# A change to a kernel

A Trainium2 kernel in raw Bass. Each change is traced through the code before it is run; then its result is given, and at the end why.

## The inputs

The reference program's inputs, by name, type and shape:

~~~text
x: float32 [32, 32, 256]
ctx_512: float32 [32, 257, 128]
L0_xattn_Wq: float32 [256, 256]
L0_xattn_bq: float32 [256]
L0_xattn_Wk: float32 [128, 256]
L0_xattn_bk: float32 [256]
L0_xattn_Wv: float32 [128, 256]
L0_xattn_bv: float32 [256]
L0_xattn_Wo: float32 [256, 256]
L0_xattn_bo: float32 [256]
L0_attn_gain: float32 []
L0_attn_w_q: float32 [256, 256]
L0_attn_w_k: float32 [256, 256]
L0_attn_w_v: float32 [256, 256]
L0_attn_w_o: float32 [256, 256]
L0_ffn_gate_w: float32 [8, 256]
L0_ffn_beta: float32 [8]
L0_ffn_gate_proj_w: float32 [8, 256, 512]
L0_ffn_up_proj_w: float32 [8, 256, 512]
L0_ffn_down_proj_w: float32 [8, 512, 256]
L0_ffn_shared_gate_w: float32 [1, 256, 512]
L0_ffn_shared_up_w: float32 [1, 256, 512]
L0_ffn_shared_down_w: float32 [1, 512, 256]
~~~

## The kernel

This version passes the check below. Parts that the changes do not touch are left out, as marked.

~~~python
import concourse.bass as bass
from concourse import mybir
from contextlib import ExitStack
F32 = mybir.dt.float32
F32R = mybir.dt.float32r
F16 = mybir.dt.float16
I32 = mybir.dt.int32
U32 = mybir.dt.uint32
ALU = mybir.AluOpType
ACT = mybir.ActivationFunctionType
AX = mybir.AxisListType
B, S, E = 32, 32, 256
LK, C = 257, 128
H, D = 16, 16
NE, M = 8, 512
P = 128
TOK = B * S
NT = TOK // P
SPT = P // S
G = 4
CB = 8
NCH = B // CB
CT = CB * S
LKP = LK + 1
TILES = (2 * TOK + NE * (P - 1)) // P
LN_EPS = 1e-5
MP_EPS = 1e-4
MP_MIX = 0.5 / (0.5 ** 2 + 0.5 ** 2) ** 0.5
ATT_SHIFT = -20.0
VW = S + 1
def perceiver_kernel(nc, a, out, xs_dram, ys_dram):
    ctx = ExitStack()
    with ctx:
        def sb(name, shape, dt=F32, stack=ctx):
            return stack.enter_context(nc.sbuf_tensor(name, shape, dt))
        def sem(name):
            return ctx.enter_context(nc.semaphore(name))
        bank = [ctx.enter_context(nc.psum_tensor(f"bank{i}", [P, 512], F32)) for i in range(8)]
        ident = sb("ident", [P, P])
        ident16 = sb("ident16", [P, P], F16)
        head_mask = sb("head_mask", [P, 8, 16])
        quad_mask = sb("quad_mask", [P, 4])
        tri = sb("tri", [P, P])
        ones = sb("ones", [P, P])
        iota_i = sb("iota_i", [P, 32], I32)
        iota_f = sb("iota_f", [P, 32])
        eps_ln = sb("eps_ln", [P, 1])
        shift_c = sb("shift_c", [P, 1])
        x = sb("x", [P, NT, E])
        xn = sb("xn", [P, NT, E])
        xnT = sb("xnT", [P, 2, TOK])
        acc = sb("acc", [P, NT, E])
        ln_st = sb("ln_st", [P, NT, 6])
        ln_mv = sb("ln_mv", [P, NT, 2])
        ln_rs = sb("ln_rs", [P, NT])
        wq = sb("wq", [P, 2, E])
# ... lines 57 to 116 left out
        bd = [sb(f"bd{i}", [P, 4, P], F32, sbk) for i in range(2)]
        rden = [sb(f"rden{i}", [P, 4], F32, sbk) for i in range(2)]
        oT = sb("oT", [P, 2, TOK], F32, sbk)
        sbk.close()
        sc = ExitStack()
        wdn = sb("wdn", [P, NE, 4, E], F32, sc)
        xrow = [sb(f"xrow{i}", [P, E], F32, sc) for i in range(2)]
        xT = [sb(f"xT{i}", [P, 2, P], F32, sc) for i in range(2)]
        sg = [sb(f"sg{i}", [P, M], F32, sc) for i in range(2)]
        hid = [sb(f"hid{i}", [P, M], F32, sc) for i in range(2)]
        hT = [sb(f"hT{i}", [P, 4, P], F32, sc) for i in range(2)]
        yrow = [sb(f"yrow{i}", [P, E], F32, sc) for i in range(2)]
        yg = [sb(f"yg{i}", [P, 2, E], F32, sc) for i in range(2)]
        lg = sb("lg", [P, NT, NE], F32, sc)
        sel = sb("sel", [P, NT, NE], F32, sc)
        top = sb("top", [P, NT, 8], F32, sc)
        tidx = sb("tidx", [P, NT, 8], U32, sc)
        tix = sb("tix", [P, 2, NT], F32, sc)
        oh = sb("oh", [P, 2, NT, NE], F32, sc)
        both = sb("both", [P, NT, NE], F32, sc)
        tmp = sb("tmp", [P, 2, NT, NE], F32, sc)
        gate = sb("gate", [P, 2, NT], F32, sc)
        before = sb("before", [P, NE, NT + 1], F32, sc)
# ... lines 140 to 144 left out
        tend = sb("tend", [P, NE + 1], F32, sc)
        cmpj = sb("cmpj", [P, 24, NE], F32, sc)
        te_f = sb("te_f", [P, 24], F32, sc)
        te_i = sb("te_i", [P, 24], I32, sc)
        sl_f = sb("sl_f", [P, 2, NT], F32, sc)
        sl_i = sb("sl_i", [P, 2, NT], I32, sc)
        sb("spacer", [P, 128], F32, sc)
        wgu = sb("wgu", [P, NE, 2, 2, M], F32, sc)
        sgu = sb("sgu", [P, 2, 2, M], F32, sc)
        sdn = sb("sdn", [P, 4, E], F32, sc)
        sc.close()
        def s_(names):
            return [sem(n) for n in names.split()]
        ld_x, ld_w, ld_m, ld_b, ld_s, ld_e, ld_d, zero_row, xs_zero = s_("ld_x ld_w ld_m ld_b ld_s ld_e ld_d zero_row xs_zero")
        ld_c = s_("ld_c0 ld_c1")
        pool_k, pool_c, dve_c, act_c = s_("pool_k pool_c dve_c act_c")
        ln_stat, ln_dev, ln_rows, ln_tr, ln_outA, ln_outV = s_("ln_stat ln_dev ln_rows ln_tr ln_outA ln_outV")
        res_bias = sem("res_bias")
        wkt_ps, wkt_ok, cl_ok, gwt_ok = s_("wkt_ps wkt_ok cl_ok gwt_ok")
        w4_sq, w4_rt, w4_n, w4_ps, w4_ok = s_("w4_sq w4_rt w4_n w4_ps w4_ok")
        Q_ps, q_out, q_his, q_los = s_("Q_ps q_out q_his q_los")
        QP_ps, qp_his, qp_los = s_("QP_ps qp_his qp_los")
        C_ps, c_his, c_los = s_("C_ps c_his c_los")
        V_ps, v_his, v_los = s_("V_ps v_his v_los")
        S_ps, mx, mxb, nmx, KB_ps, kb_out, exps, p_his, p_los, p_last = s_("S_ps mx mxb nmx KB_ps kb_out exps p_his p_los p_last")
        T_ps, t_out, U_ps, u_out = s_("T_ps t_out U_ps u_out")
        VL_ps, vl_out, heads_ok, CC_ps, cc_out, WO_ps, x2_ok = s_("VL_ps vl_out heads_ok CC_ps cc_out WO_ps x2_ok")
        QK_ps, qk_out, sq_ok, ss_ok, rt_ok, VT_ps, vt_out = s_("QK_ps qk_out sq_ok ss_ok rt_ok VT_ps vt_out")
        qkn_ok, qbA, qbP, SB_ps, exb, bd_ok, OB_ps, o_out, W2_ps, x3_ok = s_("qkn_ok qbA qbP SB_ps exb bd_ok OB_ps o_out W2_ps x3_ok")
        LG_ps, both_ok, RK_ps, gl_ok, ge_ok, te_ok, slot_ok, scat = s_("LG_ps both_ok RK_ps gl_ok ge_ok te_ok slot_ok scat")
        row_in, y_st, g_in = s_("row_in0 row_in1"), s_("y_st0 y_st1"), s_("g_in0 g_in1")
        XT_ps, xt_out, G_ps, GU_ps, silu_ok, hid_ok, HT_ps, ht_out, Y_ps, y_out = s_("XT_ps xt_out G_ps GU_ps silu_ok hid_ok HT_ps ht_out Y_ps y_out")
        o_ok, stored = s_("o_ok stored")
        N_SMALL, N_BIAS = 7, 4
        x_rows = a["x"].rearrange("b s e -> (b s) e").rearrange("(t p) e -> p t e", p=P)
        out_rows = out.rearrange("b s e -> (b s) e").rearrange("(t p) e -> p t e", p=P)
        c_rows = a["ctx_512"][:, 0:256, :].rearrange("b (t p) c -> p b t c", p=P)
        ps_s = bank[0:4]
        ps_t = bank[4:6]
        ps_x = bank[6]
        ps_u = bank[7]
        def wait(eng, s, v):
            if not isinstance(v, int) or v > 0:
                eng.wait_ge(s, v)
        def heads(v):
            return v.rearrange("p (h d) -> p h d", d=D)
        with nc.Block() as block:
            @block.sync
            def _(sp):
                sp.dma_start(x[:, 0:4, :], x_rows[:, 0:4, :]).then_inc(ld_x, 16)
                sp.dma_start(x[:, 4:8, :], x_rows[:, 4:8, :]).then_inc(ld_x, 16)
                sp.dma_start(wk[:, :], a["L0_xattn_Wk"]).then_inc(ld_w, 16)
                sp.dma_start(wq[:, :, :], a["L0_xattn_Wq"].rearrange("(k p) n -> p k n", p=P)).then_inc(ld_w, 16)
                sp.dma_start(wv[:, :], a["L0_xattn_Wv"]).then_inc(ld_w, 16)
                for dst, name in ((bq, "bq"), (bk, "bk")):
                    sp.dma_start(dst[:, :], a["L0_xattn_" + name].rearrange("(k p) -> p k", p=P), allow_slow_non_contiguous=True).then_inc(ld_w, 16)
                def context(c, h):
                    b0 = c * CB + 4 * h
                    for t in range(2):
                        sp.dma_start(cin[h][:, :, t, :], c_rows[:, bass.ds(b0, 4), t, :]).then_inc(ld_c[h], 16)
                    sp.dma_start(crow[h][:, :, :], a["ctx_512"][bass.ds(b0, 4), 256:257, :].rearrange("b a c -> a b c")).then_inc(ld_c[h], 16)
                context(0, 0)
                context(0, 1)
                sp.dma_start(last_all[:, :], a["ctx_512"][:, 256, :]).then_inc(ld_m, 16)
                sp.dma_start(gw[:, :], a["L0_ffn_gate_w"]).then_inc(ld_m, 16)
                for n, w in enumerate(("w_q", "w_k", "w_v", "w_o")):
                    sp.dma_start(wraw[:, n, :, :], a["L0_attn_" + w].rearrange("(o p) n -> p o n", p=P)).then_inc(ld_m, 16)
                sp.dma_start(wo[:, :, :], a["L0_xattn_Wo"].rearrange("(k p) n -> p k n", p=P)).then_inc(ld_m, 16)
                with sp.Fori(0, NCH - 1) as i:
                    for h in range(2):
                        sp.wait_ge(C_ps, i * CB + 4 * (h + 1))
                        context(i + 1, h)
                sp.wait_ge(WO_ps, NT)
                sp.dma_start(sgu[:, 0, :, :], a["L0_ffn_shared_gate_w"].rearrange("a (k p) m -> p (a k) m", p=P)).then_inc(ld_s, 16)
                sp.dma_start(sgu[:, 1, :, :], a["L0_ffn_shared_up_w"].rearrange("a (k p) m -> p (a k) m", p=P)).then_inc(ld_s, 16)
                sp.dma_start(sdn[:, :, :], a["L0_ffn_shared_down_w"].rearrange("a (k p) n -> p (a k) n", p=P)).then_inc(ld_s, 16)
                for e in range(NE):
                    sp.dma_start(wgu[:, e, 0, :, :], a["L0_ffn_gate_proj_w"][e].rearrange("(k p) m -> p k m", p=P)).then_inc(ld_e, 16)
                    sp.dma_start(wgu[:, e, 1, :, :], a["L0_ffn_up_proj_w"][e].rearrange("(k p) m -> p k m", p=P)).then_inc(ld_e, 16)
                sp.wait_ge(W2_ps, NT)
                for e in range(NE):
                    sp.dma_start(wdn[:, e, :, :], a["L0_ffn_down_proj_w"][e].rearrange("(k p) n -> p k n", p=P)).then_inc(ld_d, 16)
                def rows_in(n, s):
                    sp.dma_start(xrow[s][:, :], xs_dram[bass.ds(n * P, P), :]).then_inc(row_in[s], 16)
                def rows_out(n, s):
                    sp.wait_ge(y_out, n + 1 + NT)
                    sp.dma_start(ys_dram[bass.ds(n * P, P), :], yrow[s][:, :]).then_inc(y_st[s], 16)
                sp.wait_ge(scat, 16 * 2 * NT)
                rows_in(0, 0)
                rows_in(1, 1)
                for k in range(TILES):
                    if k + 2 < TILES:
                        sp.wait_ge(XT_ps, k + 1)
                        rows_in(k + 2, k % 2)
                    rows_out(k, k % 2)
                for t in range(NT):
                    sp.wait_ge(o_ok, t + 1)
                    sp.dma_start(out_rows[:, t, :], acc[:, t, :]).then_inc(stored, 16)
                sp.wait_ge(stored, 16 * NT)
            @block.gpsimd
            def _(pool):
                n = [0]
                def link(ins):
                    n[0] += 1
                    ins.then_inc(pool_c, 1)
                    pool.wait_ge(pool_c, n[0])
                for ap, v in ((ones, 1.0), (ident, 0.0), (tri, 1.0), (quad_mask, 1.0), (eps_ln, LN_EPS), (shift_c, ATT_SHIFT)):
                    link(pool.memset(ap[:, :], v))
                link(pool.memset(head_mask[:, :, :], 1.0))
# ... lines 254 to 261 left out
                link(pool.affine_select(out=quad_mask[:, :], in_=quad_mask[:, :], compare_op=ALU.is_ge, fill=0.0,
                                        base=S - 1, pattern=[[S, 4]], channel_multiplier=-1))
                link(pool.affine_select(out=tri[:, :], in_=tri[:, :], compare_op=ALU.is_ge, fill=0.0,
                                        base=-1, pattern=[[1, P]], channel_multiplier=-1))
                pool.iota(iota_i[:, :], pattern=[[1, 32]], base=0, channel_multiplier=0).then_inc(pool_k, 1)
                pool.dma_start(bv[:, :], a["L0_xattn_bv"].partition_broadcast(P)).then_inc(ld_b, 16)
                pool.dma_start(bo[:, :], a["L0_xattn_bo"].partition_broadcast(P)).then_inc(ld_b, 16)
                pool.dma_start(beta[:, :], a["L0_ffn_beta"].partition_broadcast(P)).then_inc(ld_b, 16)
                pool.dma_start(gain[:, :], a["L0_attn_gain"].partition_broadcast(P)).then_inc(ld_b, 16)
                pool.memset(acc[:, 0, :], 0.0).then_inc(zero_row, 1)
                pool.wait_ge(zero_row, 1)
                for j in range(TILES):
                    pool.dma_start(xs_dram[j * P:(j + 1) * P, :], acc[:, 0, :]).then_inc(xs_zero, 16)
                pool.wait_ge(ln_rows, NT)
                pool.wait_ge(ld_b, 16 * N_BIAS)
                for t in range(NT):
                    pool.tensor_tensor(out=x[:, t, :], in0=x[:, t, :], in1=bo[:, :], op=ALU.add).then_inc(res_bias, 1)
                def split(c, j):
                    g = c * CB + j
                    pool.wait_ge(exps, g * G + G)
                    wait(pool, T_ps, (g - 1) * 2)
                    pool.tensor_copy(stats[:, bass.ds(g, 1), 1, :],
                                     prob[j % 4][:, :, 256:257].rearrange("p g a -> p a g")).then_inc(p_last, 1)
                    pool.tensor_scalar(out=p_hi[j % 2][:, :, :], in0=prob[j % 4][:, :, 0:256], scalar1=1.0, scalar2=0.0,
                                       op0=ALU.mult, op1=ALU.add).then_inc(p_his, 1)
                    pool.wait_ge(p_his, g + 1)
                    pool.tensor_tensor(out=p_lo[j % 2][:, :, :], in0=prob[j % 4][:, :, 0:256], in1=p_hi[j % 2][:, :, :],
                                       op=ALU.subtract).then_inc(p_los, 1)
# ... lines 290 to 298 left out
                for t in range(NT):
                    pool.wait_ge(qkn_ok, t + 1)
                    wait(pool, SB_ps, 2 * (t - 1))
                    for b in (2, 3):
                        last = pool.tensor_scalar(out=qb[t % 2][:, :, b, :], in0=qn[t % 2][:, :].rearrange("p (h n) -> p h n", h=2),
                                                  scalar1=quad_mask[:, b:b + 1], scalar2=1.0, op0=ALU.mult, op1=ALU.mult)
                    last.then_inc(qbP, 1)
                pool.wait_ge(slot_ok, 1)
                pool.wait_ge(xs_zero, 16 * TILES)
                for t in range(NT):
                    for r in range(2):
                        pool.indirect_dma_start(xs_dram, bass.IndirectOffsetOnAxis(ap=sl_i[:, r, t:t + 1], axis=0),
                                                xn[:, t, :], None).then_inc(scat, 16)
                pool.wait_ge(y_st[0], 16 * (TILES // 2 + 1))
                pool.wait_ge(y_st[1], 16 * (TILES // 2))
                for t in range(NT):
                    wait(pool, o_ok, t - 1)
                    for r in range(2):
                        pool.indirect_dma_start(yg[t % 2][:, r, :], None, ys_dram,
                                                bass.IndirectOffsetOnAxis(ap=sl_i[:, r, t:t + 1], axis=0)).then_inc(g_in[t % 2], 16)
            @block.scalar
            def _(act):
                def copy(o, i):
                    return act.activation(o, i, ACT.Copy)
                def layer_norm(k, banks):
                    act.wait_ge(ln_stat, k + 1)
                    act.activation(ln_rs[:, :], ln_mv[:, :, 1], ACT.Sqrt, bias=eps_ln[:, 0:1]).then_inc(ln_dev, 1)
                    for h in range(2):
                        act.wait_ge(ln_tr, 4 * k + 2 * h + 1)
                        copy(xnT[:, 0, h * 512:(h + 1) * 512], banks[2 * h][:, :]).then_inc(ln_outA, 1)
                act.wait_ge(pool_k, 1)
                layer_norm(0, bank)
                act.wait_ge(w4_sq, 1)
# ... lines 332 to 338 left out
                def q_hi_(c):
                    act.wait_ge(q_out, 2 * c + 2)
                    copy(q_hi[:, :, :], q_f[:, :, :]).then_inc(q_his, 1)
                def c_hi_(c, j):
                    g = c * CB + j
                    act.wait_ge(C_ps, g + 1)
                    wait(act, S_ps, 2 * (g - 3))
                    copy(cT_hi[j % 4][:, 0:LK], ps_x[:, 0:LK]).then_inc(c_his, 1)
                def v_hi_(c, j):
                    g = c * CB + j
                    act.wait_ge(V_ps, g + 1)
                    copy(v_hi[j][:, :, :], ps_x[:, :].rearrange("p (t n) -> p t n", t=2)).then_inc(v_his, 1)
                def qp_view(t, p):
                    g, h0 = p // 2, 2 * (p % 2)
                    return t[:, :, g, h0:h0 + 2, :].rearrange("f b h q -> f h b q")
                def qp_hi_(c, p):
                    act.wait_ge(QP_ps, c * CB + p + 1)
                    if p == 0:
                        wait(act, S_ps, 2 * CB * c)
                    copy(qp_view(qp_hi, p), ps_s[p % 4][:, :].rearrange("f (h b q) -> f h b q", h=2, b=CB)).then_inc(qp_his, 1)
                def exp_(c, j, half):
                    n = c * CB + j
                    act.wait_ge(nmx, 2 * n + half + 1)
                    if half == 0:
                        wait(act, p_los, n - 3)
                        wait(act, p_last, n - 3)
                    for g in (2 * half, 2 * half + 1):
                        act.activation(prob[j % 4][:, g, :], ps_s[g][:, 0:LK], ACT.Exp, bias=negmax[j % 4][:, g:g + 1],
                                       accum_out=stats[:, bass.ds(n, 1), 0, g:g + 1]).then_inc(exps, 1)
                def step(c, j, ahead):
                    if j + 2 < CB:
                        exp_(c, j + 2, 0)
                    if j + 3 < CB:
                        c_hi_(c, j + 3)
                    if j + 2 < CB:
                        exp_(c, j + 2, 1)
                    if j + 3 < CB:
                        v_hi_(c, j + 3)
# ... lines 377 to 435 left out
                act.wait_ge(gl_ok, 1)
                act.activation(gate[:, :, :], gate[:, :, :], ACT.Exp, scale=-1.0).then_inc(ge_ok, 1)
                def silu(q):
                    s = q % 2
                    act.wait_ge(G_ps, q + 1)
                    wait(act, hid_ok, q - 1)
                    act.activation(sg[s][:, :], bank[2 * s][:, :], ACT.Silu).then_inc(silu_ok, 1)
                def hidden(q):
                    act.wait_ge(HT_ps, q + 1)
                    wait(act, Y_ps, q - 1)
                    copy(hT[q % 2][:, :, :], bank[5][:, :].rearrange("p (k n) -> p k n", k=4)).then_inc(ht_out, 1)
# ... lines 447 to 457 left out
            def _(dve):
                n = [0]
                def link(ins):
                    n[0] += 1
                    ins.then_inc(dve_c, 1)
                    dve.wait_ge(dve_c, n[0])
                def tt(o, i0, i1, op):
                    return dve.tensor_tensor(out=o, in0=i0, in1=i1, op=op)
                def layer_norm(k, banks, ready):
# ... lines 467 to 475 left out
                    for t in range(NT):
                        dve.tensor_scalar(out=xn[:, t, :], in0=x[:, t, :], scalar1=ln_mv[:, t, 0:1], scalar2=ln_rs[:, t:t + 1],
                                          op0=ALU.subtract, op1=ALU.mult).then_inc(ln_rows, 1)
                    for h in range(2):
                        dve.wait_ge(ln_tr, 4 * k + 2 * h + 2)
                        dve.tensor_copy(xnT[:, 1, h * 512:(h + 1) * 512], banks[2 * h + 1][:, :]).then_inc(ln_outV, 1)
                def x_in(t):
                    if t == 0:
                        dve.wait_ge(ld_x, 32)
                layer_norm(0, bank, x_in)
                dve.wait_ge(pool_k, 1)
                dve.tensor_copy(iota_f[:, :], iota_i[:, :]).then_inc(dve_c, 1)
                link(dve.tensor_copy(ident16[:, :], ident[:, :]))
# ... lines 489 to 493 left out
                link(last)
                dve.wait_ge(ld_w, 80)
                link(dve.tensor_copy(wv_hi[:, :], wv[:, :]))
                link(tt(wv_lo[:, :], wv[:, :], wv_hi[:, :].bitcast(F32), ALU.subtract))
# ... lines 498 to 508 left out
                def q_out_(c):
# ... lines 510 to 513 left out
                    for h in range(2):
                        dve.tensor_scalar(out=q_f[:, h, :], in0=ps_u[:, h * CT:(h + 1) * CT], scalar1=bq[:, h:h + 1],
                                          scalar2=float(D) ** -0.5, op0=ALU.add, op1=ALU.mult).then_inc(q_out, 1)
                    dve.wait_ge(q_his, c + 1)
                    tt(q_lo[:, :, :], q_f[:, :, :], q_hi[:, :, :].bitcast(F32), ALU.subtract).then_inc(q_los, 1)
                def c_lo_(c, j):
                    dve.wait_ge(c_his, c * CB + j + 1)
                    tt(cT_lo[j % 4][:, 0:LK], ps_x[:, 0:LK], cT_hi[j % 4][:, 0:LK].bitcast(F32), ALU.subtract).then_inc(c_los, 1)
                def v_lo_(c, j):
                    dve.wait_ge(v_his, c * CB + j + 1)
                    tt(v_lo[j][:, :, :], ps_x[:, :].rearrange("p (t n) -> p t n", t=2), v_hi[j][:, :, :], ALU.subtract).then_inc(v_los, 1)
                def qp_view(t, p):
                    g, h0 = p // 2, 2 * (p % 2)
                    return t[:, :, g, h0:h0 + 2, :].rearrange("f b h q -> f h b q")
                def qp_lo_(c, p):
                    dve.wait_ge(qp_his, c * CB + p + 1)
                    for h in range(2):
                        last = tt(qp_view(qp_lo, p)[:, h, :, :], ps_s[p % 4][:, h * CT:(h + 1) * CT].rearrange("f (b q) -> f b q", b=CB),
                                  qp_view(qp_hi, p)[:, h, :, :].bitcast(F32), ALU.subtract)
                    last.then_inc(qp_los, 1)
# ... lines 534 to 556 left out
                def t_out_(c, j, kt):
                    g = c * CB + j
                    dve.wait_ge(T_ps, 2 * g + kt + 1)
                    wait(dve, U_ps, g - 1)
                    dve.tensor_copy(pT[j % 2][:, kt, :, :].rearrange("p s n -> p (s n)").bitcast(U32),
                                    ps_t[kt][:, :].bitcast(U32)).then_inc(t_out, 1)
# ... lines 563 to 571 left out
                def step(c, j):
                    if j + 2 < CB:
                        max_(c, j + 2, 0)
                    t_out_(c, j, 0)
                    if j + 2 < CB:
                        max_(c, j + 2, 1)
                    t_out_(c, j, 1)
                    if j + 3 < CB:
                        c_lo_(c, j + 3)
                    u_out_(c, j)
                    if j + 3 < CB:
                        v_lo_(c, j + 3)
                def prelude(c, tail):
# ... lines 585 to 606 left out
                    if tail:
                        step(c - 1, CB - 1)
                    step(c, 0)
                    step(c, 1)
                dve.wait_ge(ld_m, 16 * N_SMALL)
                dve.wait_ge(ld_b, 16 * N_BIAS)
                dve.wait_ge(xs_zero, 16 * TILES)
                for w in range(4):
                    tt(wsq[:, 2 * w:2 * w + 2, :], wraw[:, w, :, :], wraw[:, w, :, :], ALU.mult).then_inc(dve_c, 1)
                n[0] += 4
                dve.wait_ge(dve_c, n[0])
                dve.tensor_reduce(wss[:, :, :], wsq.rearrange("p (w o) n -> p w o n", o=2), axis=AX.X, op=ALU.add).then_inc(w4_sq, 1)
                dve.wait_ge(w4_rt, 1)
                link(dve.tensor_scalar(out=wsc[:, :, :], in0=wsc[:, :, :], scalar1=E ** -0.5, scalar2=MP_EPS, op0=ALU.mult, op1=ALU.add))
                link(dve.reciprocal(wsc[:, :, :], wsc[:, :, :]))
                link(dve.tensor_scalar(out=wsc[:, :, :], in0=wsc[:, :, :], scalar1=gain[:, 0:1], scalar2=E ** -0.5, op0=ALU.mult, op1=ALU.mult))
                for w in range(4):
                    for o in range(2):
                        dve.tensor_scalar(out=wraw[:, w, o, :], in0=wraw[:, w, o, :], scalar1=wsc[:, w, o:o + 1], scalar2=None,
                                          op0=ALU.mult).then_inc(w4_n, 1)
                dve.wait_ge(wkt_ps, 2)
                dve.tensor_copy(gwT[:, :, :], bank[5][:, 0:16].rearrange("p (k e) -> p k e", k=2)).then_inc(gwt_ok, 1)
                link(dve.tensor_copy(clT[:, :], bank[5][:, 32:64]))
                dve.tensor_copy(clb[:, :, :], clT[:, :].rearrange("p (b a) -> p b a", a=1).to_broadcast([P, B, S])).then_inc(cl_ok, 1)
                prelude(0, False)
                with dve.Fori(0, NCH - 1) as i:
# ... lines 633 to 648 left out
                for t in range(NT):
                    dve.wait_ge(VL_ps, t + 1)
                    tt(heads(vl[t % 2][:, :]), heads(bank[t % 4][:, 0:E]),
                       sp_tok[:, 1, t, :].rearrange("p (h a) -> p h a", a=1).to_broadcast([P, H, D]), ALU.mult).then_inc(vl_out, 1)
                    dve.wait_ge(vl_out, t + 1)
                    link(tt(acc[:, t, :], acc[:, t, :], vl[t % 2][:, :], ALU.add))
                    link(tt(heads(acc[:, t, :]), heads(acc[:, t, :]),
                            rsum[:, t, :].rearrange("p (h a) -> p h a", a=1).to_broadcast([P, H, D]), ALU.mult))
                    tt(acc[:, t, :], acc[:, t, :], bv[:, :], ALU.add).then_inc(heads_ok, 1)
                dve.wait_ge(res_bias, NT)
                def x2_(t):
                    dve.wait_ge(WO_ps, t + 1)
                    tt(x[:, t, :], x[:, t, :], bank[t % 4][:, 0:E], ALU.add).then_inc(x2_ok, 1)
                    dve.wait_ge(x2_ok, t + 1)
                layer_norm(1, bank, x2_)
                link(dve.memset(vT[:, :, :, S:VW], 1.0))
                link(dve.memset(vT[:, :, B:B + 2, 0:S], 0.0))
                for t in range(NT):
                    dve.wait_ge(sq_ok, t + 1)
                    dve.tensor_reduce(ss[:, t, :], sq[t % 2][:, :].rearrange("p (h d) -> p h d", d=D), axis=AX.X, op=ALU.add).then_inc(ss_ok, 1)
                dve.wait_ge(rt_ok, 1)
                link(dve.tensor_scalar(out=rn[:, :, :], in0=rn[:, :, :], scalar1=D ** -0.5, scalar2=MP_EPS, op0=ALU.mult, op1=ALU.add))
# ... lines 671 to 680 left out
                def mask_(u):
                    dve.wait_ge(exb, u + 1)
                    wait(dve, OB_ps, u - 1)
                    tt(bd[u % 2][:, :, :], ex[u % 2][:, :, :],
                       head_mask[:, :, :].rearrange("p n (a k) -> p a (n k)", a=1).to_broadcast([P, 4, P]), ALU.mult).then_inc(bd_ok, 1)
                def o_(u):
                    t, h = u // 2, u % 2
                    dve.wait_ge(OB_ps, u + 1)
                    blk = bank[4 + u % 4][:, 0:4 * 3 * VW].rearrange("p (b n) -> p b n", b=4)
                    link(dve.reciprocal(rden[u % 2][:, :], blk[:, :, S]))
                    tt(oT[:, h, t * P:(t + 1) * P].rearrange("p (b s) -> p b s", b=4), blk[:, :, 0:S],
                       rden[u % 2][:, :].rearrange("p (b a) -> p b a", a=1).to_broadcast([P, 4, S]), ALU.mult).then_inc(o_out, 1)
                norm_(0)
                norm_(1)
# ... lines 695 to 705 left out
                def x3_(t):
                    dve.wait_ge(W2_ps, t + 1)
                    link(tt(xn[:, t, :], xn[:, t, :], bank[t % 4][:, 0:E], ALU.add))
                    dve.scalar_tensor_tensor(out=x[:, t, :], in0=xn[:, t, :], scalar=MP_MIX, in1=x[:, t, :], op0=ALU.mult,
                                             op1=ALU.add).then_inc(x3_ok, 1)
                    dve.wait_ge(x3_ok, t + 1)
                layer_norm(2, bank, x3_)
# ... lines 713 to 725 left out
                link(last)
                tt(both[:, :, :], oh[:, 0, :, :], oh[:, 1, :, :], ALU.add).then_inc(both_ok, 1)
                for r in range(2):
                    last = tt(tmp[:, r, :, :], oh[:, r, :, :], lg[:, :, :], ALU.mult)
                link(last)
                dve.tensor_reduce(gate[:, :, :], tmp[:, :, :, :], axis=AX.X, op=ALU.add).then_inc(gl_ok, 1)
                link(dve.memset(cz[:, :, 0:1], 0.0))
                link(dve.memset(cm[:, :, :], 1.0))
# ... lines 734 to 744 left out
                link(dve.tensor_scalar(out=sel[:, 1, :], in0=tend[:, 0:NE], scalar1=float(P), scalar2=None, op0=ALU.mult))
                link(tt(slot[:, :, :], before[:, :, 0:NT].rearrange("p e t -> p t e"), sel[:, 1:2, :].to_broadcast([P, NT, NE]), ALU.add))
                link(tt(slot[:, :, :], slot[:, :, :], bank[4][:, 128:192].rearrange("p (t e) -> p t e", t=NT), ALU.add))
                for r in range(2):
                    last = tt(tmp[:, r, :, :], oh[:, r, :, :], slot[:, :, :], ALU.mult)
                link(last)
                link(dve.tensor_reduce(sl_f[:, :, :], tmp[:, :, :, :], axis=AX.X, op=ALU.add))
                dve.tensor_copy(sl_i[:, :, :], sl_f[:, :, :]).then_inc(slot_ok, 1)
                link(tt(cmpj[:, :, :], iota_f[:, 0:24].rearrange("p (j a) -> p j a", a=1).to_broadcast([P, 24, NE]),
                        tend[:, 1:NE + 1].rearrange("p (a e) -> p a e", a=1).to_broadcast([P, 24, NE]), ALU.is_ge))
                link(dve.tensor_reduce(te_f[:, :], cmpj[:, :, :], axis=AX.X, op=ALU.add))
                dve.tensor_scalar(out=te_i[:, :], in0=te_f[:, :], scalar1=float(NE - 1), scalar2=None, op0=ALU.min).then_inc(te_ok, 1)
                dve.wait_ge(ge_ok, 1)
                link(dve.tensor_scalar(out=gate[:, :, :], in0=gate[:, :, :], scalar1=1.0, scalar2=None, op0=ALU.add))
                link(dve.reciprocal(gate[:, :, :], gate[:, :, :]))
                def up(q):
                    s = q % 2
                    dve.wait_ge(silu_ok, q + 1)
                    dve.wait_ge(GU_ps, q + 1)
                    wait(dve, HT_ps, q - 1)
                    tt(hid[s][:, :], sg[s][:, :], bank[2 * s + 1][:, :], ALU.mult).then_inc(hid_ok, 1)
                def xt_(k):
                    dve.wait_ge(XT_ps, k + 1)
                    dve.tensor_copy(xT[k % 2][:, :, :], bank[4][:, 0:256].rearrange("p (k n) -> p k n", k=2)).then_inc(xt_out, 1)
                def y_(q):
                    s = q % 2
                    dve.wait_ge(Y_ps, q + 1)
                    if q < NT:
                        tt(acc[:, q, :], x[:, q, :], bank[6 + s][:, 0:E], ALU.add).then_inc(y_out, 1)
                    else:
                        wait(dve, y_st[s], (q - NT) // 2 * 16)
                        dve.tensor_copy(yrow[s][:, :], bank[6 + s][:, 0:E]).then_inc(y_out, 1)
                up(0)
                for q in range(NT - 1):
                    up(q + 1)
                    y_(q)
                y_(NT - 1)
                xt_(0)
                xt_(1)
                up(NT)
                for k in range(TILES):
                    if k + 2 < TILES:
                        xt_(k + 2)
                    if k + 1 < TILES:
                        up(NT + k + 1)
                    y_(NT + k)
                for t in range(NT):
                    dve.wait_ge(g_in[t % 2], 32 * (t // 2 + 1))
                    link(dve.scalar_tensor_tensor(out=acc[:, t, :], in0=yg[t % 2][:, 0, :], scalar=gate[:, 0, t:t + 1], in1=acc[:, t, :],
                                                  op0=ALU.mult, op1=ALU.add))
                    dve.scalar_tensor_tensor(out=acc[:, t, :], in0=yg[t % 2][:, 1, :], scalar=gate[:, 1, t:t + 1], in1=acc[:, t, :],
                                             op0=ALU.mult, op1=ALU.add).then_inc(o_ok, 1)
            @block.tensor
            def _(pe):
                def mm(o, l, r, first=True, last=True):
                    return pe.matmul(o, l, r, start=first, stop=last)
                def layer_norm(k, banks):
                    for h in range(2):
                        pe.wait_ge(ln_rows, NT * k + 4 * h + 4)
                        for f in range(2):
                            for t in range(4):
                                last = pe.transpose(banks[2 * h + f][:, t * P:(t + 1) * P], xn[:, 4 * h + t, f * P:(f + 1) * P], ident[:, :])
                            last.then_inc(ln_tr, 1)
                pe.wait_ge(pool_k, 1)
                pe.wait_ge(ld_w, 80)
                for k in range(2):
                    last = pe.transpose(bank[4][:, k * P:(k + 1) * P], wk[:, k * P:(k + 1) * P], ident[:, :])
                last.then_inc(wkt_ps, 1)
                layer_norm(0, bank)
                pe.wait_ge(ld_m, 16 * N_SMALL)
                for k in range(2):
                    pe.transpose(bank[5][:, 8 * k:8 * k + 8], gw[:, k * P:(k + 1) * P], ident[0:NE, 0:NE])
                pe.transpose(bank[5][:, 32:64], last_all[:, :], ident[0:B, 0:B]).then_inc(wkt_ps, 1)
                pe.wait_ge(w4_n, 8)
                pe.wait_ge(ln_outA, 2)
# ... lines 820 to 827 left out
                def split3(o, l_hi, l_lo, r_hi, r_lo):
                    mm(o, l_hi, r_hi, True, False)
                    mm(o, l_hi, r_lo, False, False)
                    return mm(o, l_lo, r_hi, False, True)
                def q_(c):
                    wait(pe, u_out, (c - 1) * CB + CB - 2)
                    for h in range(2):
                        for k in range(2):
                            last = mm(ps_u[:, h * CT:(h + 1) * CT], wq[:, k, h * P:(h + 1) * P], xnT[:, k, bass.ds(c * CT, CT)], k == 0, k == 1)
                    last.then_inc(Q_ps, 1)
                def kb_(c):
                    pe.wait_ge(q_out, 2 * c + 2)
                    for t in range(2):
                        for k in range(2):
                            last = mm(ps_u[:, t * H + 8 * k:t * H + 8 * k + 8], q_f[:, k, t * P:(t + 1) * P], bkm[:, k, :])
                    last.then_inc(KB_ps, 1)
                def c_(c, j):
                    if j % 4 == 0:
                        pe.wait_ge(ld_c[j // 4], (c + 1) * 48)
                    wait(pe, v_los, c * CB + j)
                    for t in range(2):
                        pe.transpose(ps_x[:, t * P:(t + 1) * P], cin[j // 4][:, j % 4, t, :], ident[:, :])
                    pe.transpose(ps_x[:, 256:257], crow[j // 4][0:1, j % 4, :], ident[0:1, 0:1]).then_inc(C_ps, 1)
                def v_(c, j):
                    pe.wait_ge(c_his, c * CB + j + 1)
                    pe.wait_ge(c_los, c * CB + j + 1)
                    for t in range(2):
                        k = slice(t * P, (t + 1) * P)
                        last = split3(ps_x[:, t * E:(t + 1) * E], cT_hi[j % 4][:, k], cT_lo[j % 4][:, k], wv_hi[:, :], wv_lo[:, :])
                    last.then_inc(V_ps, 1)
# ... lines 858 to 904 left out
                def step(c, j):
                    if j + 2 < CB:
                        s_half(c, j + 2, 0)
                    t_(c, j, 0)
                    if j + 2 < CB:
                        s_half(c, j + 2, 1)
                    t_(c, j, 1)
                    if j + 3 < CB:
                        c_(c, j + 3)
                    u_(c, j)
                    if j + 3 < CB:
                        v_(c, j + 3)
# ... lines 917 to 1021 left out
                def expert(k):
                    te[k] = pe.value_load(te_i[0:1, k:k + 1], min_val=0, max_val=NE - 1)
                def up_half(q, n):
                    s = q % 2
                    if n == 0:
                        wait(pe, silu_ok, q - 1)
                        if q >= NT:
                            pe.wait_ge(xt_out, q - NT + 1)
                    else:
                        wait(pe, hid_ok, q - 1)
                    for k in range(2):
                        if q < NT:
                            l, r = xnT[:, k, q * P:(q + 1) * P], sgu[:, n, k, :]
                        else:
                            l = xT[s][:, k, :]
                            r = wgu[:, bass.ds(te[q - NT], 1), n, k, :].rearrange("p a m -> p (a m)")
                        last = mm(bank[2 * s + n][:, :], l, r, k == 0, k == 1)
                    last.then_inc(G_ps if n == 0 else GU_ps, 1)
                def hidden(q):
                    pe.wait_ge(hid_ok, q + 1)
                    wait(pe, ht_out, q)
                    for k in range(4):
                        last = pe.transpose(bank[5][:, k * P:(k + 1) * P], hid[q % 2][:, k * P:(k + 1) * P], ident[:, :])
                    last.then_inc(HT_ps, 1)
                def down(q):
                    s = q % 2
                    pe.wait_ge(ht_out, q + 1)
                    wait(pe, y_out, q - 1)
                    for k in range(4):
                        if q < NT:
                            r = sdn[:, k, :]
                        else:
                            r = wdn[:, bass.ds(te[q - NT], 1), k, :].rearrange("p a m -> p (a m)")
                        last = mm(bank[6 + s][:, 0:E], hT[s][:, k, :], r, k == 0, k == 3)
                    last.then_inc(Y_ps, 1)
                def rows(k):
                    pe.wait_ge(row_in[k % 2], (k // 2 + 1) * 16)
                    wait(pe, xt_out, k)
                    for f in range(2):
                        last = pe.transpose(bank[4][:, f * P:(f + 1) * P], xrow[k % 2][:, f * P:(f + 1) * P], ident[:, :])
                    last.then_inc(XT_ps, 1)
                pe.wait_ge(ld_s, 16 * 3)
                up_half(0, 0)
                up_half(0, 1)
                pe.wait_ge(both_ok, 1)
                mm(bank[4][:, 64:128], ones[:, :], both[:, :, :].rearrange("p t e -> p (t e)"))
# ... lines 1068 to 1078 left out
                rows(1)
                pe.wait_ge(ld_e, 16 * 2 * NE)
                up_half(NT, 0)
                expert(1)
                up_half(NT, 1)
                pe.wait_ge(ld_d, 16 * NE)
                for k in range(TILES):
                    q = NT + k
# ... lines 1087 to 1096 left out
_INS = ['x', 'ctx_512', 'L0_xattn_Wq', 'L0_xattn_bq', 'L0_xattn_Wk', 'L0_xattn_bk', 'L0_xattn_Wv', 'L0_xattn_bv',
# ... lines 1098 to 1100 left out
def kernel(**inputs):
# ... lines 1102 to 1105 left out
    nc = _bacc.Bacc("TRN2", target_bir_lowering=False, num_devices=1)
    arrays, aps = {}, {}
    for name in _INS:
        v = _np.ascontiguousarray(inputs[name])
        if v.ndim == 0:
            v = v.reshape(1)
        arrays[f"in_{name}"] = v
        aps[name] = nc.dram_tensor(f"in_{name}", v.shape, _mybir.dt.from_np(v.dtype), kind="ExternalInput").ap()
    out = nc.dram_tensor("out_0", (B, S, E), F32, kind="ExternalOutput").ap()
    xs = nc.dram_tensor("routed_rows", [TILES * P, E], F32).ap()
    ys = nc.dram_tensor("expert_rows", [TILES * P, E], F32).ap()
    perceiver_kernel(nc, aps, out, xs, ys)
    r = _run(nc, [arrays], core_ids=[0])
    return r.results[0]["out_0"]
~~~

## The check

Each version is built for the chip and then run in the instruction-level simulator with its race detector on. The run must end, and the outputs must be finite and agree with the reference within bounds. A version can fail by a data race, a semaphore race, a deadlock, NaN or inf, wrong values, a read of memory that it has not written, or a refusal by the build. The simulator fills memory that was never written with NaN and refuses most reads of bytes that still belong to an earlier tile. The race detector takes semaphore waits and drains, with what follows from them, as order. Queue order serves between TensorE's matmuls and transposes, except in the row-tile case below; on another engine it does not order a compute instruction's write after an earlier compute instruction's read, whatever the distance. It also counts as data races, when nothing orders them, two engines on one PSUM bank and 32-partition quadrant, reads included; two matmuls from different row tiles of one tiling mode into one bank and quadrant; and two Pool instructions in which different Q7 cores both read or both write the same 16 partitions, the cores being counted from each operand's start partition. A wait on an engine's compute instruction covers its earlier compute instructions. Most reads of SBUF or PSUM bytes last written under another tensor's name are refused, padding included.

## Change 1, to the kernel above

~~~diff
--- before.py
+++ after.py
@@ -28,7 +28,9 @@
 MP_MIX = 0.5 / (0.5 ** 2 + 0.5 ** 2) ** 0.5
 ATT_SHIFT = -20.0
 VW = S + 1
-def perceiver_kernel(nc, a, out, xs_dram, ys_dram):
+RW = E + 8
+NR = 4
+def perceiver_kernel(nc, a, out, xs_dram):
     ctx = ExitStack()
     with ctx:
         def sb(name, shape, dt=F32, stack=ctx):
@@ -47,7 +49,9 @@
         eps_ln = sb("eps_ln", [P, 1])
         shift_c = sb("shift_c", [P, 1])
         x = sb("x", [P, NT, E])
-        xn = sb("xn", [P, NT, E])
+        xrows = sb("xrows", [P, NT, RW])
+        xn = xrows[:, :, 0:E]
+        pad_row = sb("pad_row", [P, RW])
         xnT = sb("xnT", [P, 2, TOK])
         acc = sb("acc", [P, NT, E])
         ln_st = sb("ln_st", [P, NT, 6])
@@ -120,13 +124,14 @@
         sbk.close()
         sc = ExitStack()
         wdn = sb("wdn", [P, NE, 4, E], F32, sc)
-        xrow = [sb(f"xrow{i}", [P, E], F32, sc) for i in range(2)]
+        xrow = [sb(f"xrow{i}", [P, RW], F32, sc) for i in range(NR)]
+        ghit = [sb(f"ghit{i}", [P, 2], F32, sc) for i in range(2)]
+        gsel = [sb(f"gsel{i}", [P, 1], F32, sc) for i in range(2)]
         xT = [sb(f"xT{i}", [P, 2, P], F32, sc) for i in range(2)]
         sg = [sb(f"sg{i}", [P, M], F32, sc) for i in range(2)]
         hid = [sb(f"hid{i}", [P, M], F32, sc) for i in range(2)]
         hT = [sb(f"hT{i}", [P, 4, P], F32, sc) for i in range(2)]
         yrow = [sb(f"yrow{i}", [P, E], F32, sc) for i in range(2)]
-        yg = [sb(f"yg{i}", [P, 2, E], F32, sc) for i in range(2)]
         lg = sb("lg", [P, NT, NE], F32, sc)
         sel = sb("sel", [P, NT, NE], F32, sc)
         top = sb("top", [P, NT, 8], F32, sc)
@@ -148,14 +153,14 @@
         te_i = sb("te_i", [P, 24], I32, sc)
         sl_f = sb("sl_f", [P, 2, NT], F32, sc)
         sl_i = sb("sl_i", [P, 2, NT], I32, sc)
-        sb("spacer", [P, 128], F32, sc)
+        sb("spacer", [P, 640], F32, sc)
         wgu = sb("wgu", [P, NE, 2, 2, M], F32, sc)
         sgu = sb("sgu", [P, 2, 2, M], F32, sc)
         sdn = sb("sdn", [P, 4, E], F32, sc)
         sc.close()
         def s_(names):
             return [sem(n) for n in names.split()]
-        ld_x, ld_w, ld_m, ld_b, ld_s, ld_e, ld_d, zero_row, xs_zero = s_("ld_x ld_w ld_m ld_b ld_s ld_e ld_d zero_row xs_zero")
+        ld_x, ld_w, ld_m, ld_b, ld_s, ld_e, ld_d, xs_pad = s_("ld_x ld_w ld_m ld_b ld_s ld_e ld_d xs_pad")
         ld_c = s_("ld_c0 ld_c1")
         pool_k, pool_c, dve_c, act_c = s_("pool_k pool_c dve_c act_c")
         ln_stat, ln_dev, ln_rows, ln_tr, ln_outA, ln_outV = s_("ln_stat ln_dev ln_rows ln_tr ln_outA ln_outV")
@@ -172,12 +177,13 @@
         QK_ps, qk_out, sq_ok, ss_ok, rt_ok, VT_ps, vt_out = s_("QK_ps qk_out sq_ok ss_ok rt_ok VT_ps vt_out")
         qkn_ok, qbA, qbP, SB_ps, exb, bd_ok, OB_ps, o_out, W2_ps, x3_ok = s_("qkn_ok qbA qbP SB_ps exb bd_ok OB_ps o_out W2_ps x3_ok")
         LG_ps, both_ok, RK_ps, gl_ok, ge_ok, te_ok, slot_ok, scat = s_("LG_ps both_ok RK_ps gl_ok ge_ok te_ok slot_ok scat")
-        row_in, y_st, g_in = s_("row_in0 row_in1"), s_("y_st0 y_st1"), s_("g_in0 g_in1")
+        row_in = s_("row_in0 row_in1 row_in2 row_in3")
+        g_hit, g_sel, added, info_ok = s_("g_hit g_sel added info_ok")
         XT_ps, xt_out, G_ps, GU_ps, silu_ok, hid_ok, HT_ps, ht_out, Y_ps, y_out = s_("XT_ps xt_out G_ps GU_ps silu_ok hid_ok HT_ps ht_out Y_ps y_out")
-        o_ok, stored = s_("o_ok stored")
+        stored = sem("stored")
         N_SMALL, N_BIAS = 7, 4
         x_rows = a["x"].rearrange("b s e -> (b s) e").rearrange("(t p) e -> p t e", p=P)
-        out_rows = out.rearrange("b s e -> (b s) e").rearrange("(t p) e -> p t e", p=P)
+        out_rows = out[0:TOK, :].rearrange("(t p) e -> p t e", p=P)
         c_rows = a["ctx_512"][:, 0:256, :].rearrange("b (t p) c -> p b t c", p=P)
         ps_s = bank[0:4]
         ps_t = bank[4:6]
@@ -210,6 +216,9 @@
                 for n, w in enumerate(("w_q", "w_k", "w_v", "w_o")):
                     sp.dma_start(wraw[:, n, :, :], a["L0_attn_" + w].rearrange("(o p) n -> p o n", p=P)).then_inc(ld_m, 16)
                 sp.dma_start(wo[:, :, :], a["L0_xattn_Wo"].rearrange("(k p) n -> p k n", p=P)).then_inc(ld_m, 16)
+                sp.wait_ge(pool_k, 3)
+                sp.dma_start(xs_dram.rearrange("(j p) e -> p j e", p=P),
+                             pad_row[:, :].rearrange("p (a e) -> p a e", a=1).to_broadcast([P, TILES, RW])).then_inc(xs_pad, 16)
                 with sp.Fori(0, NCH - 1) as i:
                     for h in range(2):
                         sp.wait_ge(C_ps, i * CB + 4 * (h + 1))
@@ -224,22 +233,21 @@
                 sp.wait_ge(W2_ps, NT)
                 for e in range(NE):
                     sp.dma_start(wdn[:, e, :, :], a["L0_ffn_down_proj_w"][e].rearrange("(k p) n -> p k n", p=P)).then_inc(ld_d, 16)
-                def rows_in(n, s):
-                    sp.dma_start(xrow[s][:, :], xs_dram[bass.ds(n * P, P), :]).then_inc(row_in[s], 16)
-                def rows_out(n, s):
-                    sp.wait_ge(y_out, n + 1 + NT)
-                    sp.dma_start(ys_dram[bass.ds(n * P, P), :], yrow[s][:, :]).then_inc(y_st[s], 16)
-                sp.wait_ge(scat, 16 * 2 * NT)
-                rows_in(0, 0)
-                rows_in(1, 1)
-                for k in range(TILES):
-                    if k + 2 < TILES:
-                        sp.wait_ge(XT_ps, k + 1)
-                        rows_in(k + 2, k % 2)
-                    rows_out(k, k % 2)
-                for t in range(NT):
-                    sp.wait_ge(o_ok, t + 1)
+                def rows_in(n):
+                    sp.dma_start(xrow[n % NR][:, :], xs_dram[n * P:(n + 1) * P, :]).then_inc(row_in[n % NR], 16)
+                for t in range(NT):
+                    sp.wait_ge(y_out, t + 1)
                     sp.dma_start(out_rows[:, t, :], acc[:, t, :]).then_inc(stored, 16)
+                    if t == NT // 2:
+                        sp.wait_ge(scat, 16 * 2 * NT)
+                        for n in range(NR):
+                            rows_in(n)
+                for n in range(NR, TILES):
+                    sp.wait_ge(XT_ps, n - NR + 1)
+                    sp.wait_ge(g_hit, n - NR + 1)
+                    sp.wait_ge(added, 16 * (n - NR + 1))
+                    rows_in(n)
+                sp.wait_ge(added, 16 * TILES)
                 sp.wait_ge(stored, 16 * NT)
             @block.gpsimd
             def _(pool):
@@ -268,10 +276,10 @@
                 pool.dma_start(bo[:, :], a["L0_xattn_bo"].partition_broadcast(P)).then_inc(ld_b, 16)
                 pool.dma_start(beta[:, :], a["L0_ffn_beta"].partition_broadcast(P)).then_inc(ld_b, 16)
                 pool.dma_start(gain[:, :], a["L0_attn_gain"].partition_broadcast(P)).then_inc(ld_b, 16)
-                pool.memset(acc[:, 0, :], 0.0).then_inc(zero_row, 1)
-                pool.wait_ge(zero_row, 1)
-                for j in range(TILES):
-                    pool.dma_start(xs_dram[j * P:(j + 1) * P, :], acc[:, 0, :]).then_inc(xs_zero, 16)
+                link(pool.memset(xrows[:, :, E:RW], 0.0))
+                pool.iota(xrows[:, :, E:E + 1].bitcast(I32), pattern=[[P, NT], [0, 1]], base=0, channel_multiplier=1).then_inc(pool_k, 1)
+                link(pool.memset(pad_row[:, :], 0.0))
+                pool.iota(pad_row[:, E:E + 1].bitcast(I32), pattern=[[1, 1]], base=TOK, channel_multiplier=1).then_inc(pool_k, 1)
                 pool.wait_ge(ln_rows, NT)
                 pool.wait_ge(ld_b, 16 * N_BIAS)
                 for t in range(NT):
@@ -304,18 +312,18 @@
                                                   scalar1=quad_mask[:, b:b + 1], scalar2=1.0, op0=ALU.mult, op1=ALU.mult)
                     last.then_inc(qbP, 1)
                 pool.wait_ge(slot_ok, 1)
-                pool.wait_ge(xs_zero, 16 * TILES)
+                pool.wait_ge(xs_pad, 16)
+                pool.wait_ge(info_ok, 1)
                 for t in range(NT):
                     for r in range(2):
                         pool.indirect_dma_start(xs_dram, bass.IndirectOffsetOnAxis(ap=sl_i[:, r, t:t + 1], axis=0),
-                                                xn[:, t, :], None).then_inc(scat, 16)
-                pool.wait_ge(y_st[0], 16 * (TILES // 2 + 1))
-                pool.wait_ge(y_st[1], 16 * (TILES // 2))
-                for t in range(NT):
-                    wait(pool, o_ok, t - 1)
-                    for r in range(2):
-                        pool.indirect_dma_start(yg[t % 2][:, r, :], None, ys_dram,
-                                                bass.IndirectOffsetOnAxis(ap=sl_i[:, r, t:t + 1], axis=0)).then_inc(g_in[t % 2], 16)
+                                                xrows[:, t, :], None).then_inc(scat, 16)
+                pool.wait_ge(stored, 16 * NT)
+                for n in range(TILES):
+                    pool.wait_ge(y_out, NT + n + 1)
+                    wait(pool, added, 16 * n)
+                    pool.indirect_dma_start(out, bass.IndirectOffsetOnAxis(ap=xrow[n % NR][:, E:E + 1].bitcast(I32), axis=0),
+                                            yrow[n % 2][:, :], None, compute_op=ALU.add).then_inc(added, 16)
             @block.scalar
             def _(act):
                 def copy(o, i):
@@ -610,7 +618,6 @@
                     step(c, 1)
                 dve.wait_ge(ld_m, 16 * N_SMALL)
                 dve.wait_ge(ld_b, 16 * N_BIAS)
-                dve.wait_ge(xs_zero, 16 * TILES)
                 for w in range(4):
                     tt(wsq[:, 2 * w:2 * w + 2, :], wraw[:, w, :, :], wraw[:, w, :, :], ALU.mult).then_inc(dve_c, 1)
                 n[0] += 4
@@ -750,13 +757,15 @@
                 link(last)
                 link(dve.tensor_reduce(sl_f[:, :, :], tmp[:, :, :, :], axis=AX.X, op=ALU.add))
                 dve.tensor_copy(sl_i[:, :, :], sl_f[:, :, :]).then_inc(slot_ok, 1)
+                dve.wait_ge(ge_ok, 1)
+                link(dve.tensor_scalar(out=gate[:, :, :], in0=gate[:, :, :], scalar1=1.0, scalar2=None, op0=ALU.add))
+                dve.wait_ge(pool_k, 3)
+                dve.tensor_copy(xrows[:, :, E + 1:E + 3], tidx[:, :, 0:2])
+                dve.reciprocal(xrows[:, :, E + 3:E + 5].rearrange("p t r -> p r t"), gate[:, :, :]).then_inc(info_ok, 1)
                 link(tt(cmpj[:, :, :], iota_f[:, 0:24].rearrange("p (j a) -> p j a", a=1).to_broadcast([P, 24, NE]),
                         tend[:, 1:NE + 1].rearrange("p (a e) -> p a e", a=1).to_broadcast([P, 24, NE]), ALU.is_ge))
                 link(dve.tensor_reduce(te_f[:, :], cmpj[:, :, :], axis=AX.X, op=ALU.add))
                 dve.tensor_scalar(out=te_i[:, :], in0=te_f[:, :], scalar1=float(NE - 1), scalar2=None, op0=ALU.min).then_inc(te_ok, 1)
-                dve.wait_ge(ge_ok, 1)
-                link(dve.tensor_scalar(out=gate[:, :, :], in0=gate[:, :, :], scalar1=1.0, scalar2=None, op0=ALU.add))
-                link(dve.reciprocal(gate[:, :, :], gate[:, :, :]))
                 def up(q):
                     s = q % 2
                     dve.wait_ge(silu_ok, q + 1)
@@ -766,14 +775,21 @@
                 def xt_(k):
                     dve.wait_ge(XT_ps, k + 1)
                     dve.tensor_copy(xT[k % 2][:, :, :], bank[4][:, 0:256].rearrange("p (k n) -> p k n", k=2)).then_inc(xt_out, 1)
+                    row = xrow[k % NR]
+                    dve.scalar_tensor_tensor(out=ghit[k % 2][:, :], in0=row[:, E + 1:E + 3], scalar=te_f[:, k:k + 1], in1=row[:, E + 3:E + 5],
+                                             op0=ALU.is_equal, op1=ALU.mult).then_inc(g_hit, 1)
                 def y_(q):
                     s = q % 2
                     dve.wait_ge(Y_ps, q + 1)
                     if q < NT:
                         tt(acc[:, q, :], x[:, q, :], bank[6 + s][:, 0:E], ALU.add).then_inc(y_out, 1)
                     else:
-                        wait(dve, y_st[s], (q - NT) // 2 * 16)
-                        dve.tensor_copy(yrow[s][:, :], bank[6 + s][:, 0:E]).then_inc(y_out, 1)
+                        k = q - NT
+                        dve.tensor_reduce(gsel[s][:, :], ghit[s][:, :], axis=AX.X, op=ALU.add).then_inc(g_sel, 1)
+                        wait(dve, added, 16 * (k - 1))
+                        dve.wait_ge(g_sel, k + 1)
+                        dve.tensor_scalar(out=yrow[s][:, :], in0=bank[6 + s][:, 0:E], scalar1=gsel[s][:, 0:1], scalar2=None,
+                                          op0=ALU.mult).then_inc(y_out, 1)
                 up(0)
                 for q in range(NT - 1):
                     up(q + 1)
@@ -788,12 +804,6 @@
                     if k + 1 < TILES:
                         up(NT + k + 1)
                     y_(NT + k)
-                for t in range(NT):
-                    dve.wait_ge(g_in[t % 2], 32 * (t // 2 + 1))
-                    link(dve.scalar_tensor_tensor(out=acc[:, t, :], in0=yg[t % 2][:, 0, :], scalar=gate[:, 0, t:t + 1], in1=acc[:, t, :],
-                                                  op0=ALU.mult, op1=ALU.add))
-                    dve.scalar_tensor_tensor(out=acc[:, t, :], in0=yg[t % 2][:, 1, :], scalar=gate[:, 1, t:t + 1], in1=acc[:, t, :],
-                                             op0=ALU.mult, op1=ALU.add).then_inc(o_ok, 1)
             @block.tensor
             def _(pe):
                 def mm(o, l, r, first=True, last=True):
@@ -1055,10 +1065,10 @@
                         last = mm(bank[6 + s][:, 0:E], hT[s][:, k, :], r, k == 0, k == 3)
                     last.then_inc(Y_ps, 1)
                 def rows(k):
-                    pe.wait_ge(row_in[k % 2], (k // 2 + 1) * 16)
+                    pe.wait_ge(row_in[k % NR], (k // NR + 1) * 16)
                     wait(pe, xt_out, k)
                     for f in range(2):
-                        last = pe.transpose(bank[4][:, f * P:(f + 1) * P], xrow[k % 2][:, f * P:(f + 1) * P], ident[:, :])
+                        last = pe.transpose(bank[4][:, f * P:(f + 1) * P], xrow[k % NR][:, f * P:(f + 1) * P], ident[:, :])
                     last.then_inc(XT_ps, 1)
                 pe.wait_ge(ld_s, 16 * 3)
                 up_half(0, 0)
@@ -1111,9 +1121,8 @@
             v = v.reshape(1)
         arrays[f"in_{name}"] = v
         aps[name] = nc.dram_tensor(f"in_{name}", v.shape, _mybir.dt.from_np(v.dtype), kind="ExternalInput").ap()
-    out = nc.dram_tensor("out_0", (B, S, E), F32, kind="ExternalOutput").ap()
-    xs = nc.dram_tensor("routed_rows", [TILES * P, E], F32).ap()
-    ys = nc.dram_tensor("expert_rows", [TILES * P, E], F32).ap()
-    perceiver_kernel(nc, aps, out, xs, ys)
+    out = nc.dram_tensor("out_0", (TOK + P, E), F32, kind="ExternalOutput").ap()
+    xs = nc.dram_tensor("routed_rows", [TILES * P, RW], F32).ap()
+    perceiver_kernel(nc, aps, out, xs)
     r = _run(nc, [arrays], core_ids=[0])
-    return r.results[0]["out_0"]
+    return r.results[0]["out_0"][0:TOK].reshape(B, S, E)
~~~

### Trace

1. The diff, hunk by hunk.
 - Constants: `RW = E + 8` = 264, `NR = 4`; `ys_dram` is dropped.
 - `xn` becomes a view of `xrows` [P, 8, 264]; `pad_row` is added.
 - `sc` stack: four `xrow` of 264 floats; `ghit` and `gsel`, two each; `yg` removed; `spacer` 128 to 640.
 - Semaphores: `xs_pad`, `row_in2`, `row_in3`, `g_hit`, `g_sel`, `added`, `info_ok` come in. `zero_row`, `xs_zero`, `y_st`, `g_in`, `o_ok` go.
 - SP: one broadcast pad DMA into `xs_dram`; new row loads; shared results stored to `out` early.
 - Pool: metadata memsets and iotas; scatter of 264-wide rows; accumulating scatter into `out`.
 - DVE: the `xs_zero` wait goes; expert ids and gates are written into `xrows`; `xt_` also writes `ghit`; `y_` reduces it to `gsel` and scales; the final combine goes.
 - PE: `rows` uses `k % NR`. Host: `out` has TOK + P = 1152 rows, sliced to 1024.

2. Space and overlay. Before `wgu`, `xrow` adds 4·1056 − 2·1024 = 2176 bytes, `yg` gives back 4096 and `spacer` adds 2048. The net is +128 plus the small `ghit` and `gsel`, so `wgu` does not move down onto the attention buffers. Outside `sc`, 256 + 1056 bytes are added. The full total cannot be formed, and the growth is small.

3. Pool metadata. `link(pool.memset(xrows[:, :, E:RW], 0.0))` waits before the iota, which writes 128·t + p, matching `(t p)`. `pad_row` gets TOK + p in the same way. `pool_k` reaches 1 at `iota_i`, then 2 and 3, with linked memsets between them, so older waits for 1 still mean `iota_i`. SP's `sp.wait_ge(pool_k, 3)` covers all the `pad_row` writes. Nothing in the printed early Pool code waits on SP, so that wait can be met.

4. Routed rows. TILES = (2048 + 1016) // 128 = 23. The pad DMA writes all 23·128 rows, and Pool waits `xs_pad` 16 before scattering. Columns E+1..E+4 come from `tensor_copy` and `reciprocal(...).then_inc(info_ok, 1)`; a wait on the second covers the first. The gate add is linked before the reciprocal. Columns E+5..E+7 were zeroed. `scat` reaches 16·16 = 256, which is what SP waits for.

5. Removed waits. `xs_zero` protected the DMAs that read `acc[:, 0, :]`; those DMAs and the memset are gone. The `g_in`, `y_st` and `o_ok` waits go with `yg`, `ys_dram` and the combine.

6. Row slots. Tile n = 4 reuses `xrow[0]` after XT_ps 1, g_hit 1 and added 16, so PE, DVE and the indexed DMA are done with it. A middle tile, n = 12, waits for 9, 9 and 144; the last, n = 22, for 19, 19 and 304. PE waits `row_in[22 % 4]` for 96: tiles 2, 6, 10, 14, 18, 22 give six increments of 16. This closes.

7. Accumulating scatter. Does it touch `out` before the stores? `pool.wait_ge(stored, 16 * NT)` stands before the loop, and `wait(pool, added, 16 * n)` serializes the accumulates, as the Trainium skill requires when accumulates share bytes. Within a tile, pad indices differ by partition and a token goes to an expert once, so indices are unique. Rows 1024..1151 of `out` receive adds from pad rows, but no printed line writes them first. The host slices them off. What that accumulate reads depends on how the output tensor starts; this stays an open hazard.

8. Does the early store order deadlock? SP loads row tiles 0..3 only after `y_out` 5. `rows(1)` waits xt_out 1, and DVE issues `xt_(0)` after `y_(NT - 1)`, so `rows(1)` must follow the shared downs. Where `rows(0)` stands is in omitted lines; nothing rests on it.

9. `yrow` and `gsel` reuse. For k = 2, `yrow[0]` is rewritten after added 16, which is tile 0. The reduce overwrites `gsel[0]`, last read by the scaling of tile 0; `down(10)` waits y_out 9, that scaling's increment, and DVE then waits Y_ps 11. This is ordered. The scaling reads `gsel` after `dve.wait_ge(g_sel, k + 1)`.

10. `ghit`, with two slots. DVE order is `xt_(0)`, `xt_(1)`, `up(8)`; then at k = 0 `xt_(2)`, `up(9)`, `y_(8)`.
 - `xt_(0)` writes `ghit[0]`, and `xt_(2)` writes `ghit[0]` again (2 % 2 = 0).
 - Only then does `y_(8)`, s = 0, run `dve.tensor_reduce(gsel[s][:, :], ghit[s][:, :], ...)`.
 Tile 0's gates are gone, and the reduce takes tile 2's. At k = 10, `xt_(12)` replaces tile 10's `ghit[0]` before `y_(18)`. At k = 20, `xt_(22)` replaces tile 20's. Only k = 21 and 22 read their own gates. Values are therefore wrong for almost every routed tile.

11. Is that read ordered after the write? The write is `scalar_tensor_tensor(out=ghit[k % 2]...).then_inc(g_hit, 1)`. DVE never waits on `g_hit`; only SP does. At k = 0 the read needs g_hit 3 or something that follows it.
 - `up(9)` waits silu_ok 10, GU_ps 10 and HT_ps 8. `up_half(9, 0)` waits xt_out 2, which is `xt_(1)`. Neither reaches the write in `xt_(2)`.
 - `y_(8)` waits Y_ps 9: `down(8)` waits ht_out 9 and y_out 7. `hidden(8)` waits hid_ok 9, from `up(8)`, issued before `xt_(2)`.
 - xt_out 3 would not serve: it belongs to the copy before the `ghit` write.
 Only the `hid` multiply of `up(9)` lies between. The Trainium skill says VectorE's drain does not make a same-engine read after write safe; it also reports that one intervening operation removed the stale read on silicon. The check orders by waits and drains, and grants queue order to TensorE only. The PE loop body (lines 1087 to 1096) is omitted; a `hidden(9)` ahead of `down(8)` would supply the missing order, but no printed line shows one.

12. Is the second write to `ghit[0]` ordered after the first? `rows(2)` waits xt_out 2, the copy in `xt_(1)`, which covers the earlier write; `xt_(2)` waits XT_ps 3. This closes. A write after the previous reduce is covered by the g_sel wait.

13. Operands. The gate compare takes two SBUF inputs and a [P, 1] `te_f` scalar, all fp32 from partition 0. `te_f` may be 8 on trailing tiles, where no id matches and the gate is 0. The scaling has one PSUM input. These are legal.

14. Weighing. The fault is `ghit`: two slots for a value that must outlive the write two tiles later. It makes wrong values certain. The same read also follows a DVE write that no printed wait orders, met at `y_(8)`, before the first accumulate and before any comparison. The forecast is a data race on `ghit`, with wrong values as the result if the detector accepts the intervening operation as order. The unwritten trash rows of `out` come later.

Verdict before the run: it fails with a data race (chance of passing: 3 in 100).

### Result

The version failed with a data race.

~~~text
RaceCondition: Single-core race (core 0)
READ(ghit0) without proper synchronization with prior op WRITE(ghit0) which is DVE instruction #1009, but this READ is only synchronized with DVE instructions through #1007.
Prior Instruction I-3199 : DVE TensorScalarPtr out=[dt.float32@ghit0_set:[[2, 128], [1, 2]]] in=[dt.float32@xrow2_set+257:[[264, 128], [1, 2]], dt.float32@te_f_set+2:[[24, 128], [1, 1]], dt.float32@xrow2_set+259:[[264, 128], [1, 2]]] op0=AluOpType.is_equal reverse0=False op1=AluOpType.mult reverse1=False apply_transpose=False is_tensor_scalar_addr=False is_scalar_tensor_tensor=True is_tensor_tensor_scan=False negate_second_output=False  update:S[g_hit]++1
Current Instruction I-3205 : DVE TensorReduce wait:S[Y_ps]>=9 out=[dt.float32@gsel0_set:[[1, 128], [1, 1]]] in=[dt.float32@ghit0_set:[[2, 128], [1, 2]]] op=AluOpType.add axis=AxisListType.X  update:S[g_sel]++1
~~~

## Trying a fix

Steps 10 and 11 hold. Instruction #1009 is the `ghit0` write of `xt_(2)` (`te_f_set+2`, `xrow2_set`); the reduce of `y_(8)` is ordered only through #1007. A repair needs slots outliving two later tiles, and a DVE wait on `g_hit` before the reduce.

~~~diff
--- before.py
+++ after.py
@@ -126,5 +126,5 @@
         wdn = sb("wdn", [P, NE, 4, E], F32, sc)
         xrow = [sb(f"xrow{i}", [P, RW], F32, sc) for i in range(NR)]
-        ghit = [sb(f"ghit{i}", [P, 2], F32, sc) for i in range(2)]
+        ghit = [sb(f"ghit{i}", [P, 2], F32, sc) for i in range(NR)]
         gsel = [sb(f"gsel{i}", [P, 1], F32, sc) for i in range(2)]
         xT = [sb(f"xT{i}", [P, 2, P], F32, sc) for i in range(2)]
@@ -777,5 +777,5 @@
                     dve.tensor_copy(xT[k % 2][:, :, :], bank[4][:, 0:256].rearrange("p (k n) -> p k n", k=2)).then_inc(xt_out, 1)
                     row = xrow[k % NR]
-                    dve.scalar_tensor_tensor(out=ghit[k % 2][:, :], in0=row[:, E + 1:E + 3], scalar=te_f[:, k:k + 1], in1=row[:, E + 3:E + 5],
+                    dve.scalar_tensor_tensor(out=ghit[k % NR][:, :], in0=row[:, E + 1:E + 3], scalar=te_f[:, k:k + 1], in1=row[:, E + 3:E + 5],
                                              op0=ALU.is_equal, op1=ALU.mult).then_inc(g_hit, 1)
                 def y_(q):
@@ -786,5 +786,6 @@
                     else:
                         k = q - NT
-                        dve.tensor_reduce(gsel[s][:, :], ghit[s][:, :], axis=AX.X, op=ALU.add).then_inc(g_sel, 1)
+                        dve.wait_ge(g_hit, k + 1)
+                        dve.tensor_reduce(gsel[s][:, :], ghit[k % NR][:, :], axis=AX.X, op=ALU.add).then_inc(g_sel, 1)
                         wait(dve, added, 16 * (k - 1))
                         dve.wait_ge(g_sel, k + 1)
~~~

With four slots, `xt_(k + 4)` is the next writer of tile k's slot; it is issued after `y_(NT + k)` has waited for `g_sel` k + 1. The new wait for `g_hit` k + 1 orders the reduce after its own write and counts an earlier DVE increment, so it cannot deadlock. Space grows by two tiny tensors, and `wgu` only moves up. The main risk is the accumulate into rows 1024 to 1151 of `out`, which no printed line writes first. Chance of passing: 77 in 100.

The patched version passed the check.

The run confirms that four `ghit` slots and the DVE wait for `g_hit` k + 1 end in a pass; the patched version was not run on a chip. Together they cure the fault and give up nothing of the change but the space of two small tensors. Neither part was tested alone. The sentence above that a repair needs a DVE wait on `g_hit` is too strong. By the printed lines, `y_(NT + k)` waits for `Y_ps` NT + k + 1, which leads back through `ht_out` and `HT_ps` to the `hid_ok` increment of `up(NT + k)`. The DVE issues that `up` after the `ghit` write of `xt_(k)`. So once each tile keeps its own slot, the reduce is already ordered after its own write, and the new wait only states that order outright. The accumulate into rows 1024 to 1151 of `out` passed in the simulator.

## Why change 1 failed

With two slots, `xt_(2)` writes `ghit[0]` before `y_(8)` has read tile 0's gates from it, so the last write that the reduce follows is another tile's. The waits before the reduce reach only #1007, and the write is #1009. The check does not take VectorE queue order as order for such a read, so it reports a race. Before the change the gates stayed in `gate`, one place per token tile, whose last write was a linked reciprocal, and no loop rewrote them.

A chip would be harmed too: by the code, tiles 0 to 20 take another tile's gates (not run). The stale read itself is less sure there, since the Trainium skill's VectorE page says that one intervening DVE operation removed it in measurement.

The trace in hindsight. One clause is false: step 8 says of the place of `rows(0)` that "nothing rests on it", but SP loads row tile 0 only after `y_out` 5, so a `rows(0)` ahead of `down(4)` in the PE queue would deadlock. Steps 10 and 11 decided it. Step 11 left open a `hidden(9)` ahead of `down(8)` in left-out lines; the message shows that no such order reached the write. Step 8 also leaned on left-out lines, and the patched version ended without deadlock. Step 7's doubt over the unwritten rows 1024 to 1151 is settled for the simulator only, since the patched version keeps those accumulates. The overwritten gates that step 10 found are absent from the patched version.

To carry over. When a software-pipelined loop gains a small side buffer, count how many producer calls run before its consumer and give it that many slots, or consume it at once; then find what orders a VectorE read after the VectorE write that it needs: a wait or a drain, directly or through a chain of waits on other engines.
